# A change to a kernel

A Trainium2 kernel in raw Bass. Each change is traced through the code before it is run; then its result is given, and at the end why.

## The inputs

From the reference program:

~~~python
kernel_name = 'mk_sandwich_d1_jaxref_r8_7ae69b'
~~~

The reference program's inputs, by name, type and shape:

~~~text
L0_attn_x: float32 [2, 2048, 128]
L0_attn_qkv_w: float32 [128, 384]
L0_attn_qkv_b: float32 [384]
L0_attn_rq_w: float32 [128, 32]
L0_attn_rq_b: float32 [32]
L0_attn_rkv_w: float32 [128, 64]
L0_attn_rkv_b: float32 [64]
L0_attn_rout_w: float32 [32, 128]
L0_attn_rout_b: float32 [128]
L0_attn_out_w: float32 [128, 128]
L0_attn_out_b: float32 [128]
L0_attn_gl_w: float32 [8, 1]
L0_attn_gr_w: float32 [8, 1]
L0_ffn_W_router: float32 [128, 4]
L0_ffn_W1: float32 [4, 128, 512]
L0_ffn_b1: float32 [4, 512]
L0_ffn_Wo: float32 [512, 128]
L0_ffn_bo: float32 [128]
L0_ffn_ln_gamma: float32 [128]
L0_ffn_ln_beta: float32 [128]
~~~

## The kernel

This version passes the check below. Parts that the changes do not touch are left out, as marked.

~~~python
from contextlib import ExitStack
import concourse.bass as bass
from concourse import mybir
F32 = mybir.dt.float32
BF16 = mybir.dt.bfloat16
F32R = mybir.dt.float32r
ACT = mybir.ActivationFunctionType
ALU = mybir.AluOpType
AX = mybir.AxisListType
P = 128
B, S, D = 2, 2048, 128
T = B * S
NB = T // P
BB = S // P
H, HD = 16, 8
# ... lines 16 to 19 left out
E, I = 4, 512
# ... lines 21 to 24 left out
RING = 8
OCT = NB // RING
LATW = PC * (RING - 1) + NLAT
LC = 4
SLOTS = RING // LC
# ... lines 30 to 46 left out
class Step:
# ... lines 48 to 53 left out
    def mod(self, m):
        return self.k % m
    def times(self, a, b=0):
        if isinstance(self.i, int):
            return a * (self.period * self.i + self.k) + b
        return self.i * (a * self.period) + (a * self.k + b)
    def over(self, m, a=1, b=0):
        whole = a * (self.k // m) + b
        return whole if isinstance(self.i, int) else self.i * (a * self.period // m) + whole
# ... lines 63 to 66 left out
class Signal:
    def __init__(self, sem, owner, per=1):
        self.sem, self.owner, self.per, self.credit = sem, owner, per, LAG * per
    def after(self, step, k=None):
        k = self.per if k is None else k
        if isinstance(step.i, int) and step.times(1) >= step.count:
            step, k = Step(0, step.count - 1, step.period, step.count), self.per
        value = step.times(self.per, k + self.credit)
        return max(value, 0) if isinstance(value, int) else value
# ... lines 76 to 84 left out
class Held:
# ... lines 86 to 88 left out
    def of_attend(self, sb):
        self.wout = sb("wout", [D, D])
        self.bout = sb("bout", [P, D])
# ... lines 92 to 105 left out
        self.vst = sb("vst", [P, RING, H, VW])
        self.rqT = sb("rqT", [LD, RING * P])
# ... lines 108 to 126 left out
class InputNorm:
    def __init__(self, nc, sb, sem, X, eps_col, mhalf):
        self.nc, self.X, self.eps_col, self.mhalf = nc, X, eps_col, mhalf
# ... lines 130 to 139 left out
    def statistics(self, dve, n):
        for t in range(CT):
            self.nc.vector.bn_stats(self.stats[:, t], self.X[:, n.times(CT, t), :]).then_inc(self.s_st.sem, 1)
# ... lines 143 to 146 left out
    def deviations(self, pool, n):
        u = n.mod(2)
        pool.wait_ge(self.s_st.sem, self.s_st.after(n))
        self.nc.gpsimd.tensor_tensor(self.ve[:], self.mv[:, u, :, 1], self.eps_col[:], ALU.add)\
# ... lines 151 to 153 left out
    def apply(self, dve, n):
        u = n.mod(2)
        dve.wait_ge(self.s_rs.sem, self.s_rs.after(n))
        for t in range(CT):
            last = self.nc.vector.tensor_scalar(self.xf[:, u, t], self.X[:, n.times(CT, t), :],
# ... lines 159 to 174 left out
def sandwich(nc, x, qkv_w, qkv_b, rq_w, rq_b, rkv_w, rkv_b, rout_w, rout_b, out_w, out_b, gl_w, gr_w,
             W_router, W1, b1, Wo, bo, ln_gamma, ln_beta,
             c_ident, c_maskq, c_maskk, c_valid, c_heads, c_latrow, c_latcol, c_inpool, c_sel, c_third, c_prio, out):
    with ExitStack() as ctx:
# ... lines 179 to 187 left out
        identb = sb("identb", [P, P], BF16)
# ... lines 189 to 192 left out
        X = sb("X", [P, NB, D])
        lat_k = sb("lat_k", [LD, OCT, LH * NLAT])
        lat_v = sb("lat_v", [P, OCT, 2, D])
        scratch = (q_parts, k_parts, v_tok, rq_t)
        norm = InputNorm(nc, sb, lambda name: ctx.enter_context(nc.semaphore(name)), X, eps_col, mhalf)
# ... lines 198 to 200 left out
        held = Held(sb, lambda name, shape, dt=F32: until_attend.enter_context(nc.sbuf_tensor(name, shape, dt)))
        for_attend = [
# ... lines 203 to 207 left out
            (held.valid[:], c_valid), (held.wout[:], out_w), (held.bout[:], bcast_rows(out_b)),
# ... lines 209 to 218 left out
        project(nc, x_dram, qkv_w, qkv_b, rq_w, rq_b, rkv_w, rkv_b, rout_w, c_ident, c_inpool, c_heads, for_attend, held,
                ident, identb, filler, eps_col, eps12_col, mhalf, X, lat_k, lat_v, scratch, s_half, s_rest)
        attend(nc, held, for_ffn, norm, ident, identb, filler, eps_col, mhalf, X, lat_k, lat_v, scratch, s_half, s_rest)
        until_attend.close()
        ffn(nc, held, norm, ident, filler, eps_col, eps12_col, mhalf, X, out_dram)
# ... lines 224 to 227 left out
def project(nc, x_dram, qkv_w, qkv_b, rq_w, rq_b, rkv_w, rkv_b, rout_w, c_ident, c_inpool, c_heads, for_attend, held,
            ident, identb, filler, eps_col, eps12_col, mhalf, X, lat_k, lat_v, scratch, s_half, s_rest):
    with ExitStack() as ctx:
# ... lines 231 to 322 left out
        def clear(eng, first, last, tiles=(), slots=slice(0, SLOTS), done=s_clear):
# ... lines 324 to 327 left out
        def _(sp):
            for u in range(2):
                sp.sem_inc(s_out[u], STORES)
            def load(c):
                u = c.mod(2)
                sp.dma_start(X[:, bass.ds(c.times(CT), CT), :],
                             x_dram[:, bass.ds(c.times(CT), CT), :]).then_inc(s_x[u], 16)
            for k in range(2):
                load(chunk(0, k))
            def store(c):
                u = c.mod(2)
                cols = bass.ds(c.times(CH), CH)
# ... lines 340 to 377 left out
        def _(dve):
# ... lines 379 to 386 left out
            def statistics(c):
                u = c.mod(2)
                dve.wait_ge(s_x[u], c.over(2, 16, 16))
                dve.wait_ge(s_rstd.sem, s_rstd.after(c - 2))
                for t in range(CT):
                    nc.vector.bn_stats(stats[:, u, t, :], X[:, c.times(CT, t), :]).then_inc(s_stats.sem, 1)
# ... lines 393 to 396 left out
            def norm(c):
# ... lines 398 to 400 left out
                for t in range(CT):
                    last = nc.vector.tensor_scalar(xn[:, u, t, :], X[:, c.times(CT, t), :], mv[:, u, t, 0:1],
                                                   rstd[:, u, t:t + 1], ALU.subtract, ALU.mult)
                last.then_inc(s_xn.sem, 1)
            def evacuate(c):
                u = c.mod(2)
                for side, (bias, bank, ready) in enumerate(((bq, psQ, s_q), (bk, psK, s_k))):
                    dve.wait_ge(s_hi.sem, s_hi.after(c, side + 1))
                    dve.wait_ge(s_lo.sem, s_lo.after(c - 2, side + 1))
                    nc.vector.scalar_tensor_tensor(out=resid[:, u, side], in0=bank[:], scalar=bias[:, 0:1],
                                                   in1=split[:, u, side, 0], op0=ALU.add,
                                                   op1=ALU.subtract).then_inc(s_res.sem, 1)
                dve.wait_ge(s_v.sem, s_v.after(c))
                dve.wait_ge(s_out[u], c.over(2, STORES, STORES))
                nc.vector.tensor_tensor(
                    vt[:, u, :, :, 0:HD], psV[:].rearrange("p (t h e) -> p t h e", t=CT, h=H),
                    bv[:].rearrange("p (h e) -> p h e", h=H).unsqueeze(1).broadcast_to([P, CT, H, HD]),
                    ALU.add).then_inc(s_vt.sem, 1)
# ... lines 419 to 428 left out
            nc.vector.tensor_copy(identb[:], ident[:]).then_inc(s_consts, 1)
# ... lines 430 to 433 left out
            nc.vector.tensor_scalar(rkT[:], psL[0:LD, 0:B * NLAT], brk[:, 0:1], None,
                                    ALU.add).then_inc(s_latc, 1)
            nc.vector.tensor_scalar(rvT[:], psL[0:LD, P:P + B * NLAT], brv[:, 0:1], None,
                                    ALU.add).then_inc(s_latc, 1)
# ... lines 438 to 447 left out
            for o in range(OCT):
                b = o * B // OCT
                nc.vector.tensor_copy(lat_v[:, o], psR[:].rearrange("p (b g d) -> p b g d", b=B, g=2)[:, b])\
                  .then_inc(s_latc, 1)
        @block.gpsimd
        def _(pool):
            open_signals(pool, "pool", signals)
            pool.wait_ge(s_consts, 4)
            def deviations(c):
# ... lines 457 to 459 left out
                nc.gpsimd.tensor_tensor(var_eps[:, u], mv[:, u, :, 1], eps_col[:], ALU.add).then_inc(s_rstd.sem, 1)
# ... lines 461 to 483 left out
        def _(act):
# ... lines 485 to 488 left out
            nc.scalar.activation(warm[:], eps_col[:], ACT.Copy)
            act.wait_ge(s_w, all_weights)
            for side in range(2):
                nc.scalar.activation(wqk[:, side].rearrange("k (d h) -> k d h", h=H),
                                     wqkv[:, side * D:(side + 1) * D].rearrange("k (h d) -> k d h", h=H),
                                     ACT.Copy).then_inc(s_lanes, 1)
            def transposed(c):
                u = c.mod(2)
                act.wait_ge(s_xT.sem, s_xT.after(c))
                nc.scalar.activation(xnT[:, u], psT[u][:], ACT.Copy).then_inc(s_xTc.sem, 1)
            def high_parts(c):
                u = c.mod(2)
                act.wait_ge(s_out[u], c.over(2, STORES, STORES))
# ... lines 502 to 505 left out
            def evacuate(c):
# ... lines 507 to 510 left out
                for side in range(2):
                    act.wait_ge(s_res.sem, s_res.after(c, side + 1))
                    nc.scalar.activation(split[:, u, side, 1], resid[:, u, side], ACT.Copy)\
# ... lines 514 to 523 left out
            for dst, src in ((held.maskk, held.maskk_f), (held.lat_row, held.lat_row_f),
                             (held.lat_col, held.lat_col_f)):
                nc.scalar.activation(dst[:], src[:], ACT.Copy).then_inc(s_prep, 1)
        @block.tensor
        def _(pe):
# ... lines 529 to 533 left out
            def transpose(c):
                u = c.mod(2)
                pe.wait_ge(s_xn.sem, s_xn.after(c))
                pe.wait_ge(s_xTc.sem, s_xTc.after(c - 2))
                for t in range(CT):
                    last = nc.tensor.transpose(psT[u][:, t * P:(t + 1) * P], xn[:, u, t, :], ident[:])
                last.then_inc(s_xT.sem, 1)
                for t in range(CT):
                    last = nc.tensor.matmul(psL[:, bass.ds(c.times(CT * PC, 2 * P + t * PC), PC)],
                                            xn[:, u, t, :], in_pool[:], start=True, stop=True)
                last.then_inc(s_pool.sem, 1)
# ... lines 545 to 585 left out
def attend(nc, held, for_ffn, norm, ident, identb, filler, eps_col, mhalf, X, lat_k, lat_v, scratch, s_half, s_rest):
    with ExitStack() as ctx:
# ... lines 588 to 595 left out
            signals.append(Signal(sem(name), owner, per))
            return signals[-1]
        wout, bout, brout, glr = held.wout, held.bout, held.brout, held.glr
        maskq, maskk, never, valid = held.maskq, held.maskk, held.never, held.valid
        lat_row, lat_col = held.lat_row, held.lat_col
        qst, kst, vst, rqT = held.qst, held.kst, held.vst, held.rqT
        added = sb("added", [P, H, WIN], BF16)
        rowmax = sb("rowmax", [P, 2, H])
        minus1 = sb("minus1", [P, H])
        mparts = sb("mparts", [P, 2, 2, H], BF16)
        mrest = sb("mrest", [P, H])
        mT = sb("mT", [2 * H, 2, P], BF16)
        probs = sb("probs", [P, UN, 2 * 2 * P])
        pvs = sb("pvs", [P, 2, 4 * P])
        den = sb("den", [P, H])
        rden = sb("rden", [P, H])
        both = sb("both", [P, 4, 2, D])
        lmax = sb("lmax", [P, LH])
        lbias = sb("lbias", [P, 2, LH])
        lexp = sb("lexp", [P, LH, NLAT])
        lsum = sb("lsum", [P, LH])
        lrs = sb("lrs", [P, LH])
        lprob = sb("lprob", [P, LH * NLAT])
        lprobT = sb("lprobT", [P, 2, P])
        gated = sb("gated", [P, H, 2 * HD])
        z = sb("z", [P, H])
        ez = sb("ez", [P, H])
        ez1 = sb("ez1", [P, H])
        gate = sb("gate", [P, 2, H])
        diff = sb("diff", [P, D])
        gdiff = sb("gdiff", [P, D])
        mixed = sb("mixed", [P, D])
        mixedT = sb("mixedT", [P, P])
        y = sb("y", [P, 2, D])
        ystats = sb("ystats", [P, 6])
        ymv = sb("ymv", [P, 2, 2])
        yve = sb("yve", [P, 1])
        yrstd = sb("yrstd", [P, 1])
        yn = sb("yn", [P, D])
        psS = [ps(f"psS{u}", [P, 2, 2 * P]) for u in range(2)]
        psST = [ps(f"psST{u}", [P, 2, 2 * P]) for u in range(2)]
        psPV = ps("psPV", [P, 4 * P])
        psA = ps("psA", [P, 512])
        psB = ps("psB", [P, 512])
# ... lines 640 to 645 stand in the diff
        s_consts = sem("s_consts2")
        s_pass_dve, s_pass_pe = sem("s_pass_dve2"), sem("s_pass_pe2")
        s_mrow = [sem(f"s_mrow{u}") for u in range(2)]
        s_b1 = sem("s_b1")
        s_w1hi = sem("s_w1hi")
        s_ffn = sem("s_ffn")
        s_first = sem("s_first")
        s_lval = sem("s_lval")
        s_S = signal("s_S", "pe", UN)
        s_max = signal("s_max", "dve", UN)
        s_neg = signal("s_neg", "pool", 3)
        s_mT = signal("s_mT", "pe")
        s_mTc = signal("s_mTc", "act")
        s_ST = signal("s_ST", "pe", UN)
        s_exp = signal("s_exp", "act", UN)
        s_pv = signal("s_pv", "pe", 4)
        s_pvs = signal("s_pvs", "act")
        s_pvT = signal("s_pvT", "pe")
        s_den = signal("s_den", "dve")
        s_local = signal("s_local", "dve")
        s_lsc = signal("s_lsc", "pe")
        s_lmax = signal("s_lmax", "dve", 2)
        s_lexp = signal("s_lexp", "act", LH)
        s_lrs = signal("s_lrs", "dve")
        s_lprob = signal("s_lprob", "pool")
        s_lpT = signal("s_lpT", "pe")
        s_lpTc = signal("s_lpTc", "act")
        s_rem = signal("s_rem", "pe")
        s_remote = signal("s_remote", "dve")
        s_gated = signal("s_gated", "pool")
        s_z = signal("s_z", "dve")
        s_ez = signal("s_ez", "act")
        s_gate = signal("s_gate", "dve", 2)
        s_mix = signal("s_mix", "pool", 3)
        s_mixT = signal("s_mixT", "pe")
        s_mixTc = signal("s_mixTc", "act")
        s_proj = signal("s_proj", "pe")
        s_y = signal("s_y", "dve")
        s_ystats = signal("s_ystats", "dve", 2)
        s_yrstd = signal("s_yrstd", "pool", 2)
        s_yn = signal("s_yn", "dve")
        s_x1 = signal("s_x1", "pool")
        CONSTS = 5
        def step(i, k):
            return Step(i, k, RING, NB)
        def chunk(c):
            return Step(0, c, 2, NCH)
        def ring(n, count=1):
            return slice(n.mod(RING) * P, (n.mod(RING) + count) * P)
# ... lines 695 to 699 left out
        W1_FROM = LOOP + (OCT - 1) * RING
# ... lines 701 to 730 left out
        def _(pe):
# ... lines 732 to 750 left out
            def scores_t(n, g):
# ... lines 752 to 754 left out
                for j in range(QUADS):
                    pick = identb[:, quad(j)]
# ... lines 757 to 763 left out
                if first:
                    for j in range(QUADS):
                        nc.tensor.matmul(bank[quad(j), :, P + QD * j:P + QD * (j + 1)], identb[:, quad(j)],
                                         maskk[:, 1].unsqueeze(1).broadcast_to([P, 2, QD]),
                                         start=False, stop=False, skip_group_check=True)
                for a in range(2):
                    h = 2 * g + a
                    if not first:
                        for j in range(QUADS):
                            nc.tensor.matmul(bank[quad(j), a, 0:QD * (j + 1)], part(kst, KALL, n - 1, h, QD * j, QD),
                                             part(qst, KALL, n, h, 0, QD * (j + 1)),
                                             start=False, stop=True, skip_group_check=True)
                    for j in range(QUADS):
                        last = nc.tensor.matmul(bank[quad(j), a, P + QD * j:2 * P], part(kst, KALL, n, h, QD * j, QD),
                                                part(qst, KALL, n, h, QD * j, P - QD * j),
                                                start=False, stop=True, skip_group_check=True)
                last.then_inc(s_ST.sem, 1)
            def values(n, G):
                pe.wait_ge(s_exp.sem, s_exp.after(n, 2 * G + 2))
                if G == 0:
                    pe.wait_ge(s_pvs.sem, s_pvs.after(n - 1))
                sides = (0, 1) if n.mod(BB) else (1,)
                for side in sides:
                    for t in range(4):
                        unit, a = 2 * G + t // 2, t % 2
                        last = nc.tensor.matmul(
                            psPV[32 * t:32 * t + VW, G * P:(G + 1) * P],
                            vst[:, (n - 1 + side).mod(RING), 4 * G + t, :],
                            probs[:, unit, (2 * a + side) * P:(2 * a + side + 1) * P],
                            start=(side == sides[0]), stop=(side == 1), skip_group_check=True)
                last.then_inc(s_pv.sem, 1)
            def emit(s):
                for g in range(UN):
                    if (s + 2).live:
                        n = s + 2
                        if g % (HALF // 2) == 0 and n.mod(LC) == 0:
                            c = n.k // LC
                            pe.wait_ge(s_half[2 * g // HALF][c % SLOTS], LOADS * (c // SLOTS + 1))
                        scores(n, g)
                        if not s.live:
                            keep_warm(nc, psC[:], filler, 2 if s.k == FIRST else 1)
                    if s.live:
                        if g == 0 and s.k == 0:
                            pe.wait_ge(s_consts, CONSTS)
                        if g == 0 and s.mod(LC) == 0:
                            c = s.k // LC
                            pe.wait_ge(s_rest[c % SLOTS], 16 * 2 * (c // SLOTS + 1))
# ... lines 811 to 842 stand in the diff
                                         start=True, stop=False)
                        first = PC * (RING - 1 - s.mod(RING))
                        window = lat_col[:, s.over(RING), first:first + NLAT]
# ... lines 846 to 862 stand in the diff
                        for G in range(4):
# ... lines 864 to 876 stand in the diff
            schedule(pe, emit)
            keep_warm(nc, last_bank, filler, 11)
        @block.vector
        def _(dve):
            open_signals(dve, "dve", signals + norm.signals)
            nc.vector.memset(psPV[:], 0.0).then_inc(s_consts, 1)
            nc.vector.memset(minus1[:], -1.0).then_inc(s_consts, 1)
            nc.vector.memset(never[:], NEG).then_inc(s_consts, 1)
            for bank in psST:
                nc.vector.memset(bank[:], NEG).then_inc(s_consts, 1)
            dve.wait_ge(s_consts, CONSTS)
            def maximum(n, g, a):
                mask = maskq[:, 0 if n.mod(BB) else 1]
                if a == 0:
                    dve.wait_ge(s_S.sem, s_S.after(n, g + 1))
                    if g == 0:
                        dve.wait_ge(s_neg.sem, s_neg.after(n - 2))
                    stand(dve, s_pass_dve)
                h = 2 * g + a
                taken = nc.vector.tensor_tensor_reduce(added[:, h], psS[g % 2][:, a, 0:WIN], mask, 1.0, NEG * 4,
                                                       ALU.add, ALU.max, rowmax[:, n.mod(2), h:h + 1])
                if a == 1:
                    taken.then_inc(s_max.sem, 1)
            def prepare(k):
                b1f, b1hi, b1mid, b1rest, b1rest2 = held.b1f, held.b1hi, held.b1mid, held.b1rest, held.b1rest2
                if k == 0:
                    dve.wait_ge(s_ffn, 16 * len(for_ffn))
                    done = nc.vector.tensor_copy(b1hi[:], b1f[:])
                elif k < 9:
                    dve.wait_ge(s_b1, k)
                if k == 1:
                    done = nc.vector.tensor_tensor(b1rest[:], b1f[:], b1hi[:], ALU.subtract)
                elif k == 2:
                    done = nc.vector.tensor_copy(b1mid[:], b1rest[:])
                elif k == 3:
                    done = nc.vector.tensor_tensor(b1rest2[:], b1rest[:], b1mid[:], ALU.subtract)
                elif k == 4:
                    done = nc.vector.tensor_scalar(b1f[:], b1hi[:], held.third[:, 0:1], None, ALU.mult)
                elif k == 5:
                    done = nc.vector.tensor_scalar(b1rest[:], b1mid[:], held.third[:, 1:2], None, ALU.mult)
                elif k == 6:
                    done = nc.vector.tensor_scalar(b1hi[:], b1rest2[:], held.third[:, 2:3], None, ALU.mult)
                elif k == 7:
                    done = nc.vector.tensor_tensor(b1mid[:], b1rest[:], b1hi[:], ALU.add)
                elif k == 8:
                    done = nc.vector.tensor_tensor(held.b1p[:], b1f[:], b1mid[:], ALU.add)
                elif 9 <= k < 9 + E:
                    e = k - 9
                    dve.wait_ge(s_w1hi, e + 1)
                    done = nc.vector.tensor_tensor(held.w1lo[:, e], held.w1[:, e], held.w1hi[:, e].bitcast(F32),
                                                   ALU.subtract)
                if k < 9 + E:
                    done.then_inc(s_b1, 1)
            def emit(s):
                for g, a in ((g, a) for g in range(UN) for a in range(2)):
                    if (s + 2).live:
                        maximum(s + 2, g, a)
                    if a == 0 and isinstance(s.i, int) and PREPARE <= s.k < PREPARE + 2:
                        prepare(UN * (s.k - PREPARE) + g)
                    if (g, a) == (1, 0) and isinstance(s.i, int) and s.k > NB:
                        norm.apply(dve, chunk(s.k - NB - 1))
                    if (g, a) == (1, 0) and isinstance(s.i, int) and NB <= s.k < NB + 2:
                        dve.wait_ge(s_x1.sem, s_x1.after(step(0, CT * (s.k - NB + 1) - 1)))
                        norm.statistics(dve, chunk(s.k - NB))
                    if (g, a) == (0, 0) and (s - 3).live:
                        n = s - 3
# ... lines 943 to 953 stand in the diff
                    if (g, a) == (2, 0) and (s - 3).live:
                        n = s - 3
                        dve.wait_ge(s_yrstd.sem, s_yrstd.after(n))
# ... lines 957 to 978 stand in the diff
                        if n.mod(RING) == 0:
                            nc.vector.tensor_scalar(den[:].unsqueeze(2), sums, 1e-30, None, ALU.max)\
                              .then_inc(s_first, 1)
                            dve.wait_ge(s_first, n.over(RING, 2, 1))
                            nc.vector.reciprocal(den[:], den[:]).then_inc(s_first, 1)
                            dve.wait_ge(s_first, n.over(RING, 2, 2))
                            nc.vector.tensor_scalar(rden[:], den[:], valid[:, 0, bass.ds(n.over(RING), 1)],
# ... lines 986 to 998 stand in the diff
                        if s.mod(RING) == 0:
# ... lines 1000 to 1013 stand in the diff
                        nc.vector.bn_stats(ystats[:], y[:, n.mod(2)]).then_inc(s_ystats.sem, 1)
            schedule(dve, emit)
        @block.gpsimd
        def _(pool):
            open_signals(pool, "pool", signals + norm.signals)
            pool.wait_ge(s_consts, CONSTS)
            def emit(s):
                if (s + 1).live:
                    n = s + 1
                    u = n.mod(2)
                    pool.wait_ge(s_max.sem, s_max.after(n))
                    pool.wait_ge(s_mT.sem, s_mT.after(n - 2))
                    nc.gpsimd.tensor_tensor(mparts[:, u, 0], rowmax[:, u], minus1[:], ALU.mult)\
                      .then_inc(s_neg.sem, 1)
                    pool.wait_ge(s_neg.sem, s_neg.after(n, 1))
                    nc.gpsimd.tensor_tensor(mrest[:], rowmax[:, u], mparts[:, u, 0], ALU.add).then_inc(s_neg.sem, 1)
                    pool.wait_ge(s_neg.sem, s_neg.after(n, 2))
                    nc.gpsimd.tensor_tensor(mparts[:, u, 1], mrest[:], minus1[:], ALU.mult).then_inc(s_neg.sem, 1)
                if isinstance(s.i, int) and s.k > NB:
                    norm.deviations(pool, chunk(s.k - NB - 1))
                if (s - 3).live:
                    n = s - 3
                    pool.wait_ge(s_ystats.sem, s_ystats.after(n))
                    pool.wait_ge(s_yn.sem, s_yn.after(n - 1))
                    nc.gpsimd.tensor_tensor(yve[:], ymv[:, n.mod(2), 1:2], eps_col[:, 0:1],
                                            ALU.add).then_inc(s_yrstd.sem, 1)
                    pool.wait_ge(s_yrstd.sem, s_yrstd.after(n, 1))
                    nc.gpsimd.tensor_tensor(yrstd[:], yve[:], mhalf[:, 0:1], ALU.pow).then_inc(s_yrstd.sem, 1)
                if (s - 2).live:
                    n = s - 2
                    u = n.mod(2)
                    loc, rem = both[:, n.mod(4), 0], both[:, n.mod(4), 1]
                    pool.wait_ge(s_local.sem, s_local.after(n))
                    pool.wait_ge(s_remote.sem, s_remote.after(n))
                    nc.gpsimd.tensor_tensor(diff[:], loc, rem, ALU.subtract).then_inc(s_mix.sem, 1)
                    pool.wait_ge(s_gate.sem, s_gate.after(n))
                    pool.wait_ge(s_mix.sem, s_mix.after(n, 1))
                    nc.gpsimd.tensor_tensor(gdiff[:].rearrange("p (h e) -> p h e", h=H),
                                            diff[:].rearrange("p (h e) -> p h e", h=H),
                                            gate[:, u].unsqueeze(2).broadcast_to([P, H, HD]),
                                            ALU.mult).then_inc(s_mix.sem, 1)
# ... lines 1055 to 1060 stand in the diff
                    pool.wait_ge(s_remote.sem, s_remote.after(n))
                    pool.wait_ge(s_z.sem, s_z.after(n - 1))
                    nc.gpsimd.tensor_tensor(gated[:].rearrange("p h (a e) -> p a h e", a=2),
# ... lines 1064 to 1074 stand in the diff
                        pool.wait_ge(s_lval, s.over(RING, 1, 1))
                    pool.wait_ge(s_lpT.sem, s_lpT.after(s - 1))
                    nc.gpsimd.tensor_tensor(lprob[:].rearrange("p (h l) -> p h l", h=LH), lexp[:],
                                            lrs[:].unsqueeze(2).broadcast_to([P, LH, NLAT]),
                                            ALU.mult).then_inc(s_lprob.sem, 1)
            schedule(pool, emit)
        @block.scalar
        def _(act):
            open_signals(act, "act", signals)
            def emit(s):
                for g in range(UN):
                    if s.live:
                        act.wait_ge(s_ST.sem, s_ST.after(s, g + 1))
# ... lines 1088 to 1108 stand in the diff
                        act.wait_ge(s_proj.sem, s_proj.after(n - 1))
                        nc.scalar.activation(mixedT[:], psMix, ACT.Copy).then_inc(s_mixTc.sem, 1)
                    if g == 3 and isinstance(s.i, int) and 0 <= s.k - W1_FROM < E:
                        if s.k == W1_FROM:
                            act.wait_ge(s_ffn, 16 * len(for_ffn))
# ... lines 1114 to 1129 stand in the diff
            schedule(act, emit)
def ffn(nc, held, norm, ident, filler, eps_col, eps12_col, mhalf, X, out_dram):
    with ExitStack() as ctx:
        def sb(name, shape, dt=F32):
            return ctx.enter_context(nc.sbuf_tensor(name, shape, dt))
        def ps(name, shape, dt=F32):
            return ctx.enter_context(nc.psum_tensor(name, shape, dt))
        def sem(name):
            return ctx.enter_context(nc.semaphore(name))
        signals = []
        def signal(name, owner, per=1):
            signals.append(Signal(sem(name), owner, per))
            return signals[-1]
        wr, wo, b1p, sel, prio = held.wr, held.wo, held.b1p, held.sel, held.prio
        w1hi, w1lo = held.w1hi, held.w1lo
        bob, gamma, beta = held.bob, held.gamma, held.beta
        stats = sb("fstats", [P, 2, CT, 6])
        mv2 = sb("mv2", [P, 2, CT, 2])
        mv3 = sb("mv3", [P, 2, CT, 2])
        ve = sb("ve", [P, 2, CT])
        rstd2 = sb("rstd2", [P, 2, CT])
        rstd3 = sb("rstd3", [P, 2, CT])
        xf, s_xf = norm.xf, norm.s_xf
        XF = sb("XF", [P, 2, CT, D])
        xfT = sb("xfT", [D, 2, CH])
        xfThi = sb("xfThi", [D, 2, CH], F32R)
        xfTlo = sb("xfTlo", [D, 2, CH], F32R)
        lmx = sb("lmx", [P, CT])
        iseq = sb("iseq", [P, CT, E])
        rank = sb("rank", [P, CT, E])
        rmx = sb("rmx", [P, CT])
        onehot = sb("onehot", [P, 2, CT, 3 * E])
        onehotT = sb("onehotT", [3 * E, 2, CH], BF16)
        xehi = sb("xehi", [D, 2, E, CH], F32R)
        xelo = sb("xelo", [D, 2, E, CH], F32R)
        hT = sb("hT", [P, 2, IT, CH])
        y1 = sb("y1", [P, CT, D])
        y2 = sb("y2", [P, CT, D])
        y3 = sb("y3", [P, CT, D])
        y4 = sb("y4", [P, 2, CT, D])
        y5 = sb("y5", [P, CT, D])
        res = sb("res", [P, 2, CT, D])
        psT = ps("fpsT", [P, CH])
        psR = ps("fpsR", [P, CH])
# ... lines 1174 to 1193 left out
        s_y = signal("s_fy", "dve")
# ... lines 1195 to 1215 left out
        def _(sp):
            def emit(c):
                n = c - 2
                if n.live:
                    u = n.mod(2)
                    sp.wait_ge(s_res.sem, s_res.after(n))
                    sp.dma_start(out_dram[:, bass.ds(n.times(CT), CT), :], res[:, u]).then_inc(s_out[u], 16)
# ... lines 1223 to 1228 left out
        def _(pe):
# ... lines 1230 to 1248 left out
            def emit(c):
# ... lines 1250 to 1271 left out
                if (c - 1).live:
                    m = c - 1
                    pe.wait_ge(s_gelu.sem, s_gelu.after(m))
                    pe.wait_ge(s_y.sem, s_y.after(m - 1))
# ... lines 1276 to 1316 left out
        def _(dve):
# ... lines 1318 to 1325 left out
            def finish(n):
                u = n.mod(2)
                if not last_chunk(n):
# ... lines 1329 to 1334 left out
                    dve.wait_ge(s_out[u], n.over(2, 16, 16))
                    nc.vector.tensor_tensor(res[:, u], y5[:], X[:, bass.ds(n.times(CT), CT), :], ALU.add)\
# ... lines 1337 to 1344 left out
                dve.wait_ge(s_out[u], n.over(2, 16, 16))
                for t in range(CT):
                    last = nc.vector.scalar_tensor_tensor(out=res[:, u, t], in0=y5[:, t],
                                                          scalar=rstd3[:, u, t:t + 1],
                                                          in1=X[:, n.times(CT, t), :], op0=ALU.mult, op1=ALU.add)
                last.then_inc(s_res.sem, 1)
            def emit(c):
                if (c + 2).live and c.live:
                    norm.statistics(dve, c + 2)
                if (c + 1).live:
# ... lines 1355 to 1358 left out
                    nc.vector.tensor_reduce(lmx[:], logits, AX.X, ALU.max).then_inc(s_oh.sem, 1)
# ... lines 1360 to 1366 left out
                    nc.vector.tensor_reduce(rmx[:], rank[:], AX.X, ALU.max).then_inc(s_oh.sem, 1)
# ... lines 1368 to 1389 left out
                if (c - 1).live:
# ... lines 1391 to 1393 left out
                    nc.vector.tensor_tensor(y1[:], psY[:].rearrange("p (t d) -> p t d", t=CT), XF[:, n.mod(2)],
                                            ALU.add).then_inc(s_y.sem, 1)
                    dve.wait_ge(s_y.sem, s_y.after(n))
# ... lines 1397 to 1418 left out
                if last_chunk(c - 1):
# ... lines 1420 to 1429 left out
                    for t in range(CT):
                        last = nc.vector.scalar_tensor_tensor(out=y4[:, u, t], in0=y2[:, t],
                                                              scalar=rstd2[:, u, t:t + 1], in1=beta[:],
                                                              op0=ALU.mult, op1=ALU.add)
# ... lines 1434 to 1436 left out
        def _(pool):
            open_signals(pool, "pool", signals)
            def deviations(sig, n, which, mv, eps, rstd):
                u = n.mod(2)
                nc.gpsimd.tensor_tensor(ve[:, which], mv[:, u, :, 1], eps[:], ALU.add).then_inc(sig.sem, 1)
                pool.wait_ge(sig.sem, sig.after(n, 1))
                nc.gpsimd.tensor_tensor(rstd[:, u], ve[:, which], mhalf[:], ALU.pow).then_inc(sig.sem, 1)
            def emit(c):
                if (c + 2).live and c.live:
                    norm.deviations(pool, c + 2)
                if (c + 1).live:
# ... lines 1448 to 1450 left out
                    pool.wait_ge(s_y.sem, s_y.after(n - 2))
                    nc.gpsimd.tensor_tensor(XF[:, u], xf[:, u], bob[:].unsqueeze(1).broadcast_to([P, CT, D]),
                                            ALU.add).then_inc(s_XF.sem, 1)
# ... lines 1454 to 1461 left out
                if (c - 1).live and not last_chunk(c - 1):
# ... lines 1463 to 1468 left out
                    nc.gpsimd.tensor_tensor(y4[:, n.mod(2)], y3[:], beta[:].unsqueeze(1).broadcast_to([P, CT, D]),
                                            ALU.add).then_inc(s_aff.sem, 1)
            schedule(pool, emit)
        @block.scalar
        def _(act):
# ... lines 1474 to 1479 left out
            def emit(c):
                n = c + 1
                if n.live:
# ... lines 1483 to 1485 left out
                    nc.scalar.activation(xfT[:, u], psT[:], ACT.Copy).then_inc(s_xfTc.sem, 1)
                    act.wait_ge(s_xfTc.sem, s_xfTc.after(n))
                    nc.scalar.activation(xfThi[:, u], xfT[:, u], ACT.Copy).then_inc(s_xfThi.sem, 1)
# ... lines 1489 to 1491 left out
                if n.live:
                    act.wait_ge(s_ohT.sem, s_ohT.after(n))
                    act.wait_ge(s_h.sem, s_h.after(n - 2))
                    nc.scalar.activation(onehotT[:, u], psO[0:3 * E, :], ACT.Copy).then_inc(s_ohTc.sem, 1)
# ... lines 1496 to 1502 left out
def constants(np):
    i, j = np.arange(P)[:, None], np.arange(P)[None, :]
    own = np.where(j < i, 0.0, NEG)
    before = np.where((j >= i) & ~((i == 0) & (j == 0)), 0.0, NEG)
# ... lines 1507 to 1515 left out
    col = np.arange(LATW)[None, None, :] - PC * (RING - 1)
    o, r = np.arange(OCT)[None, :, None], np.arange(PC)[:, None, None]
    latcol = np.where(col < PC * RING * (o % (OCT // B)) + r, 0.0, NEG)
# ... lines 1519 to 1551 left out
~~~

## The check

Each version is built for the chip and then run in the instruction-level simulator with its race detector on. The run must end, and the outputs must be finite and agree with the reference within bounds. A version can fail by a data race, a semaphore race, a deadlock, NaN or inf, wrong values, a read of memory that it has not written, or a refusal by the build. The simulator fills memory that was never written with NaN and refuses most reads of bytes that still belong to an earlier tile.

## Change 1, to the kernel above

~~~diff
--- before.py
+++ after.py
@@ -640,6 +640,7 @@
         psC = ps("psC", [P, 512])
         psLS = psA[:, 0:LH * NLAT]
         psRem = psC[:, 0:D]
+        psProj = psB[:, 0:D]
         psLP = psB[:, 0:2 * P]
         psMix = psB[:, 2 * P:3 * P]
         psM = psB[0:2 * H, 3 * P:3 * P + P // 2].bitcast(BF16)
@@ -811,32 +812,26 @@
                         if g == 0:
                             pe.wait_ge(s_mrow[s.mod(2)], s.over(2, 16, 16))
                         scores_t(s, g)
-                    if g == 0 and (s - 1).live:
+                    if g == 1 and (s - 1).live:
+                        values(s - 1, 3)
+                    if g == 1 and (s + 1).live:
+                        n = s + 1
+                        pe.wait_ge(s_neg.sem, s_neg.after(n))
+                        pe.wait_ge(s_y.sem, s_y.after(s - 3))
+                        nc.tensor.transpose(psM, mparts[:, n.mod(2)].rearrange("p a h -> p (a h)"),
+                                            identb[:]).then_inc(s_mT.sem, 1)
+                    if g == 1 and (s - 1).live:
                         n = s - 1
                         pe.wait_ge(s_lprob.sem, s_lprob.after(n))
                         pe.wait_ge(s_mixTc.sem, s_mixTc.after(n - 2))
+                        pe.wait_ge(s_y.sem, s_y.after(n - 2))
                         for f in range(2):
                             last = nc.tensor.transpose(psLP[:, f * P:(f + 1) * P],
                                                        lprob[:, f * P:(f + 1) * P], ident[:])
                         last.then_inc(s_lpT.sem, 1)
-                    if g == 1 and (s - 1).live:
-                        values(s - 1, 3)
-                    if g == 2 and (s + 1).live:
-                        n = s + 1
-                        pe.wait_ge(s_neg.sem, s_neg.after(n))
-                        pe.wait_ge(s_lpTc.sem, s_lpTc.after(s - 1))
-                        nc.tensor.transpose(psM, mparts[:, n.mod(2)].rearrange("p a h -> p (a h)"),
-                                            identb[:]).then_inc(s_mT.sem, 1)
-                    if g == 2 and (s - 1).live:
-                        n = s - 1
-                        pe.wait_ge(s_lpTc.sem, s_lpTc.after(n))
-                        pe.wait_ge(s_y.sem, s_y.after(n - 2))
-                        for f in range(2):
-                            last = nc.tensor.matmul(psRem, lprobT[:, f, :],
-                                                    lat_v[:, n.over(RING), f, :],
-                                                    start=(f == 0), stop=(f == 1))
-                        last.then_inc(s_rem.sem, 1)
-                    if g == 2 and s.live:
+                    if g == 3 and s.live:
+                        values(s, 0)
+                    if g == 3 and s.live:
                         pe.wait_ge(s_lexp.sem, s_lexp.after(s - 1))
                         stand(pe, s_pass_pe)
                         nc.tensor.matmul(psLS, rqT[:, ring(s)], lat_k[:, s.over(RING), :],
@@ -846,17 +841,27 @@
                         nc.tensor.matmul(psLS, lat_row[:],
                                          window.unsqueeze(1).broadcast_to([PC, LH, NLAT]),
                                          start=False, stop=True).then_inc(s_lsc.sem, 1)
-                    if g == 3 and s.live:
-                        values(s, 0)
+                    if g == 3 and (s - 1).live:
+                        n = s - 1
+                        pe.wait_ge(s_lpTc.sem, s_lpTc.after(n))
+                        pe.wait_ge(s_local.sem, s_local.after(n - 1))
+                        for f in range(2):
+                            last = nc.tensor.matmul(psRem, lprobT[:, f, :],
+                                                    lat_v[:, n.over(RING), f, :],
+                                                    start=(f == 0), stop=(f == 1))
+                        last.then_inc(s_rem.sem, 1)
                     if g == 3 and (s - 2).live:
                         n = s - 2
                         if not (s - 1).live:
                             keep_warm(nc, last_bank, filler, 15)
                         pe.wait_ge(s_mix.sem, s_mix.after(n))
+                        pe.wait_ge(s_lpTc.sem, s_lpTc.after(s - 1))
                         if (s + 1).live:
                             pe.wait_ge(s_mTc.sem, s_mTc.after(s + 1))
                         nc.tensor.transpose(psMix, mixed[:], ident[:]).then_inc(s_mixT.sem, 1)
-                    if g == 4 and (s - 1).live:
+                    if g == 5 and s.live:
+                        values(s, 1)
+                    if g == 5 and (s - 1).live:
                         n = s - 1
                         pe.wait_ge(s_pvs.sem, s_pvs.after(n))
                         pe.wait_ge(s_remote.sem, s_remote.after(n))
@@ -864,13 +869,10 @@
                             last = nc.tensor.transpose(psC[:, G * P:(G + 1) * P],
                                                        pvs[:, n.mod(2), G * P:(G + 1) * P], ident[:])
                         last.then_inc(s_pvT.sem, 1)
-                    if g == 5 and s.live:
-                        values(s, 1)
-                    if g == 6 and (s - 2).live:
+                    if g == 5 and (s - 2).live:
                         n = s - 2
                         pe.wait_ge(s_mixTc.sem, s_mixTc.after(n))
-                        pe.wait_ge(s_local.sem, s_local.after(n + 1))
-                        nc.tensor.matmul(psC[:, 0:D], mixedT[:], wout[:], start=True,
+                        nc.tensor.matmul(psProj, mixedT[:], wout[:], start=True,
                                          stop=True).then_inc(s_proj.sem, 1)
                     if g == 7 and s.live:
                         values(s, 2)
@@ -943,11 +945,11 @@
                         dve.wait_ge(s_ystats.sem, s_ystats.after(n, 1))
                         stand(dve, s_pass_dve)
                         nc.vector.bn_aggr(ymv[:, n.mod(2)], ystats[:]).then_inc(s_ystats.sem, 1)
-                    if (g, a) == (0, 0) and (s - 2).live:
+                    if (g, a) == (1, 0) and (s - 2).live:
                         n = s - 2
                         dve.wait_ge(s_ez.sem, s_ez.after(n))
                         nc.vector.tensor_scalar(ez1[:], ez[:], 1.0, None, ALU.add).then_inc(s_gate.sem, 1)
-                    if (g, a) == (0, 1) and (s - 2).live:
+                    if (g, a) == (1, 1) and (s - 2).live:
                         n = s - 2
                         dve.wait_ge(s_gate.sem, s_gate.after(n, 1))
                         nc.vector.reciprocal(gate[:, n.mod(2)], ez1[:]).then_inc(s_gate.sem, 1)
@@ -957,22 +959,22 @@
                         dve.wait_ge(s_x1.sem, s_x1.after(n - 1))
                         nc.vector.tensor_scalar(yn[:], y[:, n.mod(2)], ymv[:, n.mod(2), 0:1], yrstd[:, 0:1],
                                                 ALU.subtract, ALU.mult).then_inc(s_yn.sem, 1)
-                    if (g, a) == (3, 0) and (s - 1).live:
+                    if (g, a) == (4, 1) and (s - 1).live:
                         n = s - 1
                         dve.wait_ge(s_rem.sem, s_rem.after(n))
                         dve.wait_ge(s_mix.sem, s_mix.after(n - 4))
                         nc.vector.tensor_tensor(both[:, n.mod(4), 1], psRem, brout[:],
                                                 ALU.add).then_inc(s_remote.sem, 1)
-                    if (g, a) == (3, 1) and s.live:
+                    if (g, a) == (4, 0) and s.live:
                         dve.wait_ge(s_lsc.sem, s_lsc.after(s))
                         nc.vector.tensor_reduce(lmax[:], psLS.rearrange("p (h l) -> p h l", h=LH),
                                                 AX.X, ALU.max).then_inc(s_lmax.sem, 1)
-                    if (g, a) == (4, 0) and s.live:
+                    if (g, a) == (5, 0) and s.live:
                         dve.wait_ge(s_lmax.sem, s_lmax.after(s, 1))
                         nc.vector.tensor_scalar(lbias[:, s.mod(2)], lmax[:], -SCALE, None,
                                                 ALU.mult).then_inc(s_lmax.sem, 1)
                     heads = psC[:].rearrange("p (h e) -> p h e", h=H)
-                    if (g, a) == (4, 1) and (s - 1).live:
+                    if (g, a) == (6, 0) and (s - 1).live:
                         n = s - 1
                         dve.wait_ge(s_pvT.sem, s_pvT.after(n))
                         sums = heads[:, :, HD:HD + 1]
@@ -986,13 +988,13 @@
                                                     None, ALU.mult).then_inc(s_den.sem, 1)
                         else:
                             nc.vector.reciprocal(rden[:].unsqueeze(2), sums).then_inc(s_den.sem, 1)
-                    if (g, a) == (5, 0) and (s - 1).live:
+                    if (g, a) == (6, 1) and (s - 1).live:
                         n = s - 1
                         dve.wait_ge(s_den.sem, s_den.after(n))
                         nc.vector.tensor_tensor(both[:, n.mod(4), 0].rearrange("p (h e) -> p h e", h=H),
                                                 heads[:, :, 0:HD], rden[:].unsqueeze(2).broadcast_to([P, H, HD]),
                                                 ALU.mult).then_inc(s_local.sem, 1)
-                    if (g, a) == (6, 0) and s.live:
+                    if (g, a) == (7, 0) and s.live:
                         dve.wait_ge(s_lexp.sem, s_lexp.after(s))
                         dve.wait_ge(s_lprob.sem, s_lprob.after(s - 1))
                         nc.vector.reciprocal(lrs[:], lsum[:]).then_inc(s_lrs.sem, 1)
@@ -1000,14 +1002,14 @@
                             dve.wait_ge(s_lrs.sem, s_lrs.after(s))
                             nc.vector.tensor_scalar(lrs[:], lrs[:], valid[:, 1, bass.ds(s.over(RING), 1)],
                                                     None, ALU.mult).then_inc(s_lval, 1)
-                    if (g, a) == (6, 1) and (s - 1).live:
-                        n = s - 1
+                    if (g, a) == (0, 1) and (s - 2).live:
+                        n = s - 2
                         dve.wait_ge(s_gated.sem, s_gated.after(n))
                         nc.vector.tensor_reduce(z[:], gated[:], AX.X, ALU.add).then_inc(s_z.sem, 1)
                     if (g, a) == (7, 0) and (s - 2).live:
                         n = s - 2
                         dve.wait_ge(s_proj.sem, s_proj.after(n))
-                        nc.vector.tensor_tensor(y[:, n.mod(2)], psC[:, 0:D], bout[:], ALU.add).then_inc(s_y.sem, 1)
+                        nc.vector.tensor_tensor(y[:, n.mod(2)], psProj, bout[:], ALU.add).then_inc(s_y.sem, 1)
                     if (g, a) == (7, 1) and (s - 2).live:
                         n = s - 2
                         dve.wait_ge(s_y.sem, s_y.after(n))
@@ -1055,6 +1057,11 @@
                     pool.wait_ge(s_mix.sem, s_mix.after(n, 2))
                     pool.wait_ge(s_mixT.sem, s_mixT.after(n - 1))
                     nc.gpsimd.tensor_tensor(mixed[:], gdiff[:], rem, ALU.add).then_inc(s_mix.sem, 1)
+                if (s - 3).live:
+                    n = s - 3
+                    pool.wait_ge(s_yn.sem, s_yn.after(n))
+                    nc.gpsimd.tensor_tensor(X[:, n.times(1), :], X[:, n.times(1), :], yn[:],
+                                            ALU.add).then_inc(s_x1.sem, 1)
                 if (s - 1).live:
                     n = s - 1
                     pool.wait_ge(s_local.sem, s_local.after(n))
@@ -1064,11 +1071,6 @@
                                             both[:, n.mod(4)].rearrange("p a (h e) -> p a h e", h=H),
                                             glr[:].unsqueeze(2).broadcast_to([P, 2, H, HD]),
                                             ALU.mult).then_inc(s_gated.sem, 1)
-                if (s - 3).live:
-                    n = s - 3
-                    pool.wait_ge(s_yn.sem, s_yn.after(n))
-                    nc.gpsimd.tensor_tensor(X[:, n.times(1), :], X[:, n.times(1), :], yn[:],
-                                            ALU.add).then_inc(s_x1.sem, 1)
                 if s.live:
                     pool.wait_ge(s_lrs.sem, s_lrs.after(s))
                     if s.mod(RING) == 0:
@@ -1088,21 +1090,20 @@
                         act.wait_ge(s_pv.sem, s_pv.after(s - 1, g // 2 + 1))
                         nc.scalar.activation(probs[:, g], psST[g % 2][:].rearrange("p a c -> p (a c)"), ACT.Exp,
                                              scale=SCALE).then_inc(s_exp.sem, 1)
-                    if g == 0 and (s - 1).live:
-                        n = s - 1
-                        act.wait_ge(s_lpT.sem, s_lpT.after(n))
-                        act.wait_ge(s_rem.sem, s_rem.after(n - 1))
-                        nc.scalar.activation(lprobT[:].rearrange("p f q -> p (f q)"), psLP,
-                                             ACT.Copy).then_inc(s_lpTc.sem, 1)
-                    if g == 2 and (s + 1).live:
+                    if g == 1 and (s + 1).live:
                         n = s + 1
                         act.wait_ge(s_mT.sem, s_mT.after(n))
+                        act.wait_ge(s_lpT.sem, s_lpT.after(s - 1))
                         nc.scalar.activation(mT[:, n.mod(2), :], psM, ACT.Copy).then_inc(s_mTc.sem, 1)
                     if g == 2 and (s - 1).live:
                         n = s - 1
                         act.wait_ge(s_pv.sem, s_pv.after(n))
                         act.wait_ge(s_pvT.sem, s_pvT.after(n - 2))
                         nc.scalar.activation(pvs[:, n.mod(2)], psPV[:], ACT.Copy).then_inc(s_pvs.sem, 1)
+                        act.wait_ge(s_lpT.sem, s_lpT.after(n))
+                        act.wait_ge(s_rem.sem, s_rem.after(n - 1))
+                        nc.scalar.activation(lprobT[:].rearrange("p f q -> p (f q)"), psLP,
+                                             ACT.Copy).then_inc(s_lpTc.sem, 1)
                     if g == 4 and (s - 2).live:
                         n = s - 2
                         act.wait_ge(s_mixT.sem, s_mixT.after(n))
@@ -1114,16 +1115,16 @@
                             nc.scalar.activation(held.sel[:], held.sel_f[:], ACT.Copy)
                         e = s.k - W1_FROM
                         nc.scalar.activation(held.w1hi[:, e], held.w1[:, e], ACT.Copy).then_inc(s_w1hi, 1)
-                    if g in (4, 5) and s.live:
-                        if g == 4:
+                    if g in (5, 6) and s.live:
+                        if g == 5:
                             act.wait_ge(s_lmax.sem, s_lmax.after(s))
                             act.wait_ge(s_lprob.sem, s_lprob.after(s - 1))
-                        for h in range(2 * (g - 4), 2 * (g - 4) + 2):
+                        for h in range(2 * (g - 5), 2 * (g - 5) + 2):
                             nc.scalar.activation(lexp[:, h], psLS[:, h * NLAT:(h + 1) * NLAT], ACT.Exp,
                                                  bias=lbias[:, s.mod(2), h:h + 1], scale=SCALE,
                                                  accum_out=lsum[:, h:h + 1]).then_inc(s_lexp.sem, 1)
-                    if g == 7 and (s - 1).live:
-                        n = s - 1
+                    if g == 0 and (s - 2).live:
+                        n = s - 2
                         act.wait_ge(s_z.sem, s_z.after(n))
                         act.wait_ge(s_gate.sem, s_gate.after(n - 1, 1))
                         nc.scalar.activation(ez[:], z[:], ACT.Exp, scale=-1.0).then_inc(s_ez.sem, 1)
~~~

### Trace

1. The diff in order.
 - psum names: `psProj = psB[:, 0:D]`, an alias inside bank psB over the first half of psLP.
 - PE g==1: values(s-1,3), then the psM transpose (drops the s_lpTc wait, gains `s_y.after(s - 3)`), then the psLP transposes (gain a wait on s_y(n-2)).
 - PE g==3: values(s,0), psLS matmuls, psRem matmuls (s_y(n-2) replaced by s_local(n-1)), psMix transpose (gains s_lpTc(s-1)).
 - PE g==5: values(s,1), psC transposes, projection into psProj (drops s_local(n+1)).
 - DVE: gate to (1,0)/(1,1), lmax (4,0), remote (4,1), lbias (5,0), den (6,0), local (6,1), lrs (7,0), z to (0,1) one trip later; y reads psProj.
 - Pool: the X add moves before gated.
 - ACT: psM copy at g==1 with an added s_lpT(s-1), psLP copy to g==2, lexp to g 5 and 6, ez to g==0 one trip later.

2. Bank psB layout: psLP columns 0 to 255, psProj 0 to 127, psMix 256 to 383, psM rows 0 to 31 from column 384. The Trainium skill's PSUM page says that two engines on one bank and quadrant collide whatever the columns, so every PE write must be ordered with every ACT or DVE access. Middle trip s=10 on PE:
 - psM(11) after s_neg(11) and s_y(7).
 - psLP(9) after s_lprob(9), s_mixTc(7), s_y(7).
 - psMix(8) after s_mix(8), s_lpTc(9), s_mTc(11).
 - psProj(8) after s_mixTc(8).
 Readers: ACT psM(11) after s_mT(11) and s_lpT(9); ACT psLP(9) after s_lpT(9); ACT psMix(8) after s_mixT(8); DVE psProj(8) after s_proj(8).

3. Can psLP(9) be written while ACT copies psM(11)? ACT holds the copy until `s_lpT.after(s - 1)`, which both PE writes precede. Can psM(11) meet the previous trip's accesses? DVE's psProj(7) read ends at s_y(7), waited for. psMix(7) was read before s_mixTc(7), which PE waited for before psProj(7). Closed.

4. First trips: psMix does not exist before s=2, so what orders psM(1) at s=0 after ACT's copy of psM(0)? At g==0 PE waits `s_mrow[s.mod(2)]` for 16, the row made from mT. The line that raises s_mrow is left out, but 16 is a DMA's increment and mT is what ACT writes from psM. The same wait stands before psM(2) at s=1. At s=1, psLP(0) comes after psM(2) and rem(0) waits s_lpTc(0). Closed on the printed waits.

5. Last trips, NB=32: at s=33 neither psM nor psLP is written, so the s_y waits at g==1 vanish. Is psMix(31) ordered after DVE's psProj(30) read from s=32? PE waits s_mix(31). Pool's part of that waits s_gate(31), raised by DVE at (1,1) of s=33, and DVE at (7,1) of s=32 had itself waited `s_y.after(n)` for 30 before bn_stats. The chain reaches PE. s_lpTc.after(32) clamps to step 31 in `Signal.after`. Closed.

6. Does the psLP transpose damage unread psM? By the Trainium skill a first_mm clears bits, not data, and the columns are disjoint. No accumulation group is open in psB: the projection is start and stop in one. psProj over psLP: the lprobT copy finished at s_lpTc(9), waited for before psMix(8) and therefore before psProj(8).

7. Bank psC now holds psRem and the four transposes. At s=10, rem(9) waits s_local(8), the last psC read of trip 9. The transposes of 9 wait s_remote(9). den(9) and local(9) wait s_pvT(9). At s=11 rem(10) waits s_local(9). At s=1, rem(0) has only credit to wait for; `keep_warm(nc, psC[:], ...)` runs only while s is not live, on the same engine. last_bank's definition is left out; the new psC accesses are ordered among themselves.

8. Bank psA: lsc(10) waits s_lexp(9); lmax reads after s_lsc(10), ACT after s_lmax(10) in full. DVE's psA read and ACT's are thus ordered. lsum is rewritten by ACT only after s_lprob(9), which follows lrs(9).

9. z chain, now two trips behind. At s=10: DVE (0,1) waits s_gated(8), raised by Pool in trip 9 after s_local(8) and s_remote(8). ACT g==0 waits s_z(8); DVE (1,0) waits s_ez(8); (1,1) raises s_gate(8). Is z overwritten before ez reads it? z(9) at s=11 follows DVE's wait on s_ez(8) in trip 10. gated(9) waits s_z(8). gate slot 0, last used by gdiff(6) in Pool trip 8, is rewritten only after gated(8) from Pool trip 9. Closed.

10. Is there a cycle in trip 10?
 - Pool takes mparts(11) after s_max(11), complete in DVE trip 9.
 - PE g==1 needs lprob(9), from Pool trip 9, whose lrs(9) comes from DVE (7,0) of trip 9.
 - ACT g==1 needs only PE g==1.
 - PE g==3 needs s_pvs(9) and s_lpTc(9) from ACT g==2, and s_mix(8), which needs s_gate(8) from DVE (1,1), fed by ACT g==0.
 - DVE (4,0) needs PE g==3; its own maximum needs scores at g==4, issued after g==3.
 - PE g==5 needs s_remote(9) from DVE (4,1) and s_mixTc(8) from ACT g==4.
 - ACT g==5 needs lmax from DVE (5,0), whose maximum needs scores issued at the start of PE g==5.
 - DVE (7,0) needs lexp from ACT g==6 and s_proj(8) from PE g==5.
 All edges point forward.

11. Pool's X add(7) before gated(9) waits s_yn(7), raised at DVE (2,0) of trip 10, which needs s_yrstd(7) from earlier in the same Pool trip. gated(9) later waits s_local(9) at DVE (6,1). No loop arises, and X's readers still wait s_x1.

12. Operands: psProj is a 128-column fp32 PSUM slice, written by a matmul and read as the one PSUM input of a DVE add. The counts per signal are unchanged: s_gate 2, s_lmax 2, s_lexp LH, s_ystats 2. The remote slot n mod 4 waits s_mix(n-4), and gated(n-4) was issued a trip before mixed(n-4). Nothing new is unwritten or out of range.

13. No fault was found. The riskiest new access is psProj sharing psB with psM and psLP; the s_y(s-3) waits at g==1, and the s_gate to s_mix chain in the last trip, close it. The arithmetic is unchanged, so a pass is forecast, with the remaining doubt in the unprinted helper waits.

Verdict before the run: it passes the check (chance of passing: 85 in 100).

### Result

The version passed the check. It also gave the right result on a Trainium2 chip.

## Why change 1 passed

A near version failed with a data race:

~~~text
PsumBankConflict: PSUM bank conflict (core 0): Activation READ(psB) and the earlier PE WRITE(psB) both use PSUM bank 6, partitions 0-31, and nothing orders them: the earlier instruction is PE instruction #688 and engine Activation is only synchronized with PE instructions through #686.
Prior Instruction I-1714 :  PE Matmult out=[dt.float32@psB_set+128:[[512, 128], [1, 128]]] in=[dt.float32@ident_set:[[128, 128], [1, 128]], dt.float32@lprob_set+128:[[256, 128], [1, 128]]] start_tensor_calc=True stop_tensor_calc=True is_transpose=True tile_size=(128, 128) tile_position=(0, 0)  update:S[s_lpT]++1
[cut]
~~~

From that version to this one:

~~~diff
--- before.py
+++ after.py
@@ -1094,4 +1094,5 @@
                         n = s + 1
                         act.wait_ge(s_mT.sem, s_mT.after(n))
+                        act.wait_ge(s_lpT.sem, s_lpT.after(s - 1))
                         nc.scalar.activation(mT[:, n.mod(2), :], psM, ACT.Copy).then_inc(s_mTc.sem, 1)
                     if g == 2 and (s - 1).live:
~~~

The change reverses two writes to psB. Before, PE wrote psLP first, and the psM transpose stood behind `pe.wait_ge(s_lpTc.sem, s_lpTc.after(s - 1))`. Now the psM transpose comes first and the two psLP transposes follow it on PE with no wait on ACT's psM copy. s_mT only says that the first transpose is done, so an ACT copy released by s_mT alone could read psB while PE still writes it. The columns are disjoint, but the rule, from the message and the Trainium skill's PSUM page, goes by bank and quadrant.

The line that keeps it right is `act.wait_ge(s_lpT.sem, s_lpT.after(s - 1))` before the copy into mT. The near version differs by that line alone. Its message names the PE write at psB+128, the f = 1 psLP transpose that raises s_lpT, as #688, while Activation is synchronized only through #686, likely the psM transpose. Partitions 0-31 fit psM's `2 * H` = 32 rows, so the reader is likely the psM copy; the message prints no ACT instruction.

The other psB pairs are ordered too: psProj against the next trip's psM by `s_y.after(s - 3)`, psMix by s_mTc and s_lpTc. The check and the chip run both passed.

The trace in hindsight. The forecast was right. Step 3 decided it: it asked whether psLP(9) could be written during ACT's copy of psM(11) and closed it with `s_lpT.after(s - 1)`, the very line whose absence fails the near version. Step 13 gave its closing emphasis to psProj and the s_y waits, a pair that no run shown here breaks. Step 4 rested on the left-out line that raises s_mrow, step 7 left last_bank open, and step 13 kept doubt about unprinted helpers; the pass settles these for the simulator's check, and the chip run gave the right result.

To carry over. When a change lets one engine write a second region of a PSUM bank right after the region another engine is about to copy, with no wait on that copy, check that the copy waits for the last such write into that bank and quadrant, not only for the write of its own columns.
